# A change to a kernel

A Trainium2 kernel in Tile. Each change is traced through the code before it is run; then its result is given, and at the end why.

## The inputs

From the reference program:

~~~python
kernel_name = 'mk_gnn_preln_d1_gnn_r16_673c24'
~~~

The reference program's inputs, by name, type and shape:

~~~text
x: float32 [1024, 512]
src: int32 [16384]
dst: int32 [16384]
L0_gnn_cond: float32 [16, 256, 512]
L0_gnn_bn_w: float32 [512]
L0_gnn_bn_b: float32 [512]
L0_gnn_gcn_in_w: float32 [512, 512]
L0_gnn_gcn_in_b: float32 [512]
L0_gnn_gcn_out_w: float32 [512, 512]
L0_gnn_gcn_out_b: float32 [512]
L0_gnn_Wq: float32 [4, 512, 512]
L0_gnn_Wk: float32 [4, 512, 512]
L0_gnn_Wv: float32 [4, 512, 512]
L0_gnn_Wo: float32 [4, 512, 512]
L0_gnn_ln2_w: float32 [4, 512]
L0_gnn_ln2_b: float32 [4, 512]
L0_gnn_ln3_w: float32 [4, 512]
L0_gnn_ln3_b: float32 [4, 512]
L0_gnn_geglu_w: float32 [4, 512, 4096]
L0_gnn_geglu_b: float32 [4, 4096]
L0_gnn_ffo_w: float32 [4, 2048, 512]
L0_gnn_ffo_b: float32 [4, 512]
~~~

## The kernel

This version passes the check below. Parts that the changes do not touch are left out, as marked.

~~~python
from contextlib import ExitStack
import concourse.bass as bass
import concourse.tile as tile
from concourse import mybir
from concourse.masks import make_identity
from concourse._compat import with_exitstack
F32 = mybir.dt.float32
F16 = mybir.dt.float16
BF16 = mybir.dt.bfloat16
I32 = mybir.dt.int32
AF = mybir.ActivationFunctionType
OP = mybir.AluOpType
AX = mybir.AxisListType
P = 128
EPS = 1e-5
RSQRT_SEED = float(0x5F3759DF)
@with_exitstack
def gnn_kernel(
    ctx: ExitStack,
    tc: tile.TileContext,
    x: bass.AP,
    src: bass.AP,
# ... lines 23 to 43 left out
):
    nc = tc.nc
    N, D = x.shape
    E = src.shape[0]
    BS, M, DC = cond.shape
    L = Wq.shape[0]
    DFF = ffo_w.shape[1]
    H = 8
    DH = D // H
    NB = N // P
    KC = D // P
    HP = H // 2
    ET = E // P
    NPG = N // BS
    NG = NB
    R = DFF // D
    MB = M // P
    assert (D, DC, DH, NPG) == (512, 512, 64, 64) and M == 256
    const = ctx.enter_context(tc.tile_pool(name="const", bufs=1))
    slots = ctx.enter_context(tc.tile_pool(name="slots", bufs=36))
    work = ctx.enter_context(tc.tile_pool(name="work", bufs=10))
    hpool = ctx.enter_context(tc.tile_pool(name="hpool", bufs=1))
    rows = ctx.enter_context(tc.tile_pool(name="rows", bufs=2))
    small = ctx.enter_context(tc.tile_pool(name="small", bufs=4))
    dram = ctx.enter_context(tc.tile_pool(name="dram", bufs=1, space=bass.MemoryType.DRAM))
    psum = ctx.enter_context(tc.tile_pool(name="psum", bufs=8, space=bass.MemoryType.PSUM))
    def bank(name):
        return psum.tile([P, 512], F32, tag="bank", name=name)
    def t512(name, dtype=F32):
        return work.tile([P, 512], dtype, tag="t512", name=name)
    def slot(name):
        return slots.tile([P, 2, 512], F32, tag="slot", name=name)
    def slots_of(n, name):
        return [slot(f"{name}_{i}") for i in range(n)]
    def load_w(w2d, name):
        w = slots_of(2, name)
        for i in range(2):
            nc.sync.dma_start(
                w[i], w2d[2 * i * P:2 * (i + 1) * P, :].rearrange("(k p) f -> p k f", p=P)
            )
        return w
    def load_row(vec, offset, name):
        t = rows.tile([P, D], F32, tag="row", name=name)
        nc.sync.dma_start(
            t, bass.AP(tensor=vec.tensor, offset=vec.offset + offset, ap=[[0, P], [1, D]])
        )
        return t
    def four(t):
        return t.rearrange("p (a b) -> p a b", a=4)
    def rsqrt(var, name, eps=0.0):
        k = var.shape[1]
        def t(n, dtype=F32):
            return small.tile([P, k], dtype, tag=f"rs_{n}{k}", name=f"{n}_{name}",
                              bufs=4 if k == 1 else 2)
        v = t("v")
        nc.vector.tensor_scalar(v, var, float(eps), None, OP.add)
        half = t("half", I32)
        nc.vector.tensor_scalar(half, v.bitcast(I32), 1, None, OP.logical_shift_right)
        y = t("y")
        nc.vector.tensor_scalar(y.bitcast(I32), half, -1.0, RSQRT_SEED, OP.mult, OP.add)
        for i in range(3):
            a = t("a")
            nc.vector.scalar_tensor_tensor(a, y, -0.5, v, OP.mult, OP.mult)
            b = t("b")
            nc.vector.tensor_tensor(b, a, y, OP.mult)
            y2 = t("y")
            nc.vector.scalar_tensor_tensor(y2, b, 1.5, y, OP.add, OP.mult)
            y = y2
        return y
    def moments(xts, name):
        n = len(xts)
        mv = small.tile([P, 2 * n], F32, tag=f"mv{n}", name=f"mv_{name}", bufs=2)
        for i, xt in enumerate(xts):
            st = small.tile([P, 6], F32, tag="st", name=f"st_{name}_{i}")
            nc.vector.bn_stats(st, xt)
            nc.vector.bn_aggr(mv[:, 2 * i:2 * i + 2], st)
        return mv, rsqrt(mv.rearrange("p (n c) -> p n c", c=2)[:, :, 1], name, EPS)
    def scaled(xts, mv, rstd, name):
        xns = []
        for i, xt in enumerate(xts):
            xn = t512(f"xn_{name}_{i}")
            nc.vector.tensor_scalar(xn, xt, mv[:, 2 * i:2 * i + 1], rstd[:, i:i + 1],
                                    OP.subtract, OP.mult)
            xns.append(xn)
        return xns
    def normalised(xts, name):
        return scaled(xts, *moments(xts, name), name)
    def transposed(t, name):
        pt = bank(f"tr_{name}")
        for k in range(4):
            nc.tensor.transpose(pt[:, k * P:(k + 1) * P], t[:, k * P:(k + 1) * P], ident)
        return pt
    ident = const.tile([P, P], F32, name="ident")
    make_identity(nc, ident)
    ones = const.tile([P, 1], F32, name="ones")
    nc.vector.memset(ones, 1.0)
    cols = const.tile([P, 4 * L * KC + 2 * KC], F32, name="cols")
    gcols = const.tile([P, L * 2 * DFF // P], F32, name="gcols")
    dinv = const.tile([P, NB], F32, name="dinv")
    c_dram = dram.tile([NB, P, N], F32, name="c_dram")
    LN2W, LN2B, LN3W, LN3B = (i * L * KC for i in range(4))
    BNW = 4 * L * KC
    BNB = BNW + KC
    hall = hpool.tile([P, NB, D], F32, name="hall")
    h = [hall[:, nb, :] for nb in range(NB)]
    cond_dram = dram.tile([NG, P, 7 * 512], F32, name="cond_dram")
    def sums_of_b(t, b11, b12, b21, b22, t1, t2, t4, t_last=None):
        t.tensor_tensor(t1, b12, b11, OP.subtract)
        t.tensor_tensor(b12, b22, b12, OP.subtract)
        t.tensor_tensor(t2, b22, t1, OP.subtract)
        (t_last or t).tensor_tensor(t4, b21, t2, OP.subtract)
    def sums_of_a(t, a11, a12, a21, a22, s1, s2, s4):
        t.tensor_tensor(s1, a21, a22, OP.add)
        t.tensor_tensor(a21, a11, a21, OP.subtract)
        t.tensor_tensor(s2, s1, a11, OP.subtract)
        t.tensor_tensor(s4, a12, s2, OP.subtract)
    def halves_of(t):
        return t.rearrange("p (a b) -> p a b", a=2)
    def cond_blocks(t):
        b = [halves_of(t[i][:, j, :]) for i in range(4) for j in range(2)]
        return [b[0], b[1], b[3], b[6], b[4], b[5], b[2]]
    def prepare_cond(g):
        t = slots_of(4, f"ct_0_{g}")
        tiles = raw_conds.pop(g)
        for i, ctile in enumerate(tiles):
            pt = transposed(ctile, f"cond_{g}_{i}")
            r0 = (i % MB) * P
            to = t[i // MB].rearrange("p a (b c) -> p a b c", b=2)[:, :, :, r0:r0 + P]
            of = pt.rearrange("p (a b c) -> p a b c", a=2, b=2)
            if i % 2:
                nc.vector.tensor_copy(to, of)
            else:
                nc.scalar.copy(to, of)
        b = [t[i][:, j, :] for i in range(4) for j in range(2)]
        sums_of_b(nc.gpsimd, b[0], b[2], b[1], b[3], b[4], b[5], b[6])
        unsaved.append((g, t))
        return cond_blocks(t)
    unsaved, raw_conds = [], {}
    def fetch_cond(g):
        if g < NG:
            raw_conds[g] = [t512(f"cond_{g}_{i}") for i in range(2 * MB)]
            for i, ctile in enumerate(raw_conds[g]):
                nc.sync.dma_start(
                    ctile, cond[2 * g + i // MB, (i % MB) * P:(i % MB + 1) * P, :]
                )
    def save_conds():
        while unsaved:
            g, t = unsaved.pop()
            for i in range(4):
                to = cond_dram[g][:, 1024 * i:min(1024 * (i + 1), 3584)]
                nc.sync.dma_start(to, t[i].rearrange("p a b -> p (a b)")[:, :to.shape[1]])
    def load_cond(l, g):
        t = slots_of(4, f"ct_{l}_{g}")
        for i in range(4):
            of = cond_dram[g][:, 1024 * i:min(1024 * (i + 1), 3584)]
            nc.sync.dma_start(t[i].rearrange("p a b -> p (a b)")[:, :of.shape[1]], of)
        return cond_blocks(t)
    def next_cond(l, g):
        if g < NG:
            conds[l, g] = load_cond(l, g) if l else prepare_cond(g)
    conds = {}
    graph = ExitStack()
    gp = graph.enter_context(tc.tile_pool(name="graph", bufs=1))
    edges_i = gp.tile([ET, 2, P], I32, name="edges_i")
    nc.sync.dma_start(edges_i[:, 0, :], src.rearrange("(t p) -> t p", p=P))
    nc.scalar.dma_start(edges_i[:, 1, :], dst.rearrange("(t p) -> t p", p=P))
    xs = slots_of(NB // 2, "x")
    xb = [xs[nb // 2][:, nb % 2, :] for nb in range(NB)]
    for nb in range(NB):
        (nc.scalar if nb % 2 else nc.sync).dma_start(xb[nb], x[nb * P:(nb + 1) * P, :])
    w_in = load_w(gcn_in_w, "w_in")
    ids_f = slot("ids_f").rearrange("p a b -> p (a b)")
    nc.gpsimd.iota(ids_f, pattern=[[1, N]], base=0, channel_multiplier=0,
                   allow_small_or_imprecise_dtypes=True)
    ids = gp.tile([P, N], F16, name="ids")
    tid = gp.tile([P, 1], I32, name="tid")
    nc.gpsimd.iota(tid, pattern=[[0, 1]], base=0, channel_multiplier=1)
    n_cols = cols.shape[1]
    prow = gp.tile([n_cols, P], F32, name="prow")
    at = 0
# ... lines 224 to 229 left out
    grow = gp.tile([P, P], F32, name="grow")
    nc.gpsimd.dma_start(grow, geglu_b.rearrange("l (c p) -> (l c) p", p=P))
    WIN = 48
    AHEAD = (WIN - N // ET) // 2
    first_of = [min(max(t * (N // ET) - AHEAD, 0), N - WIN) for t in range(ET)]
    edges_f = gp.tile([ET, 3, P], F32, name="edges_f")
    nc.vector.tensor_copy(edges_f[:, 2, :], edges_i[:, 1, :])
    first = gp.tile([P, 2], F32, name="first")
# ... lines 238 to 240 left out
    part_i = gp.tile([ET, 2, P], I32, name="part_i")
    nc.vector.tensor_scalar(part_i[:, 0, :], edges_i[:, 0, :], P - 1, None, OP.bitwise_and)
    nc.vector.tensor_scalar(part_i[:, 1, :], edges_i[:, 0, :], 7, None, OP.logical_shift_right)
    high = gp.tile([ET, P], F32, name="high")
# ... lines 245 to 249 left out
    ends = gp.tile([P, 2], F32, name="ends")
    nc.vector.tensor_reduce(ends[:, 0:1], edges_f[:, 2, :], AX.X, OP.min)
    nc.vector.tensor_reduce(ends[:, 1:2], edges_f[:, 2, :], AX.X, OP.max)
    outside = gp.tile([P, 2], F32, name="outside")
    nc.vector.tensor_tensor(outside[:, 0:1], ends[:, 0:1], first[:, 0:1], OP.is_lt)
    nc.vector.tensor_tensor(outside[:, 1:2], ends[:, 1:2], first[:, 1:2], OP.is_ge)
    pe = bank("edges")
    for i in range(2):
        nc.tensor.transpose(pe[:, i * P:(i + 1) * P], edges_f[:, i, :], ident)
    pout = bank("outside")
    nc.tensor.matmul(pout[:1, :2], ones, outside, start=True, stop=True)
    pc = bank("pc")
    nc.tensor.transpose(pc[:, :n_cols], prow, ident[:n_cols, :n_cols])
    pg = bank("pg")
    nc.tensor.transpose(pg[:, :P], grow, ident)
    edges_t = gp.tile([P, 2, ET], F32, name="edges_t")
    nc.scalar.copy(edges_t, pe[:, :2 * P].rearrange("p (a b) -> p a b", a=2))
    low_t, key_t = edges_t[:, 0, :], edges_t[:, 1, :]
    n_out = gp.tile([1, 2], F32, name="n_out")
    nc.vector.tensor_copy(n_out, pout[:1, :2])
    total_out = gp.tile([1, 1], I32, name="total_out")
    nc.vector.tensor_tensor(total_out, n_out[:, 0:1], n_out[:, 1:2], OP.add)
    nc.scalar.copy(cols, pc[:, :n_cols])
    nc.scalar.copy(gcols, pg[:, :P])
    nc.scalar.copy(ids, ids_f)
    unsorted = nc.values_load(total_out, min_val=0, max_val=2 * P)
    h0T = [slots_of(2, f"h0T{i}") for i in range(2)]
    for i in range(2):
        blocks = range(4 * i, 4 * i + 4)
        for nb, xn in zip(blocks, normalised([xb[nb] for nb in blocks], f"x{i}")):
            pt = transposed(xn, f"x{nb}")
            c0 = (nb % 4) * P
            for k in range(2):
                nc.scalar.activation(h0T[i][k][:, :, c0:c0 + P], four(pt)[:, 2 * k:2 * k + 2, :],
                                     AF.Relu)
    bmv = small.tile([P, KC, 2], F32, tag="bmv", name="bmv", bufs=1)
    bst = small.tile([P, KC, 2, 6], F32, tag="bst", name="bst", bufs=1)
# ... lines 287 to 291 left out
    bvar = small.tile([P, KC], F32, tag="bvar", name="bvar", bufs=1)
    nc.vector.tensor_copy(bvar, bmv[:, :, 1])
    brs = rsqrt(bvar, "bn", EPS)
    bscale, bmean, bshift = (small.tile([P, KC], F32, tag=f"{n}", name=f"{n}", bufs=1)
                             for n in ("bscale", "bmean", "bshift"))
    nc.vector.tensor_tensor(bscale, brs, cols[:, BNW:BNW + KC], OP.mult)
    nc.vector.tensor_tensor(bmean, bmv[:, :, 0], bscale, OP.mult)
    nc.vector.tensor_tensor(bshift, cols[:, BNB:BNB + KC], bmean, OP.subtract)
    for i in range(2):
        for k in range(KC):
            hk = h0T[i][k // 2][:, k % 2, :]
            if k % 2:
                nc.vector.tensor_scalar(hk, hk, bscale[:, k:k + 1], bshift[:, k:k + 1],
                                        OP.mult, OP.add)
            else:
                nc.scalar.activation(hk, hk, AF.Identity, bias=bshift[:, k:k + 1],
                                     scale=bscale[:, k:k + 1])
    def project_block(nb, hT, w, name, hs, scale=None):
        ph = bank(f"hw_{name}_{nb}")
        c0 = (nb % 4) * P
        for k in range(KC):
            nc.tensor.matmul(ph, hT[nb // 4][k // 2][:, k % 2, c0:c0 + P],
                             w[k // 2][:, k % 2, :], start=(k == 0), stop=(k == KC - 1))
        if scale is None:
            nc.scalar.copy(hs[nb], ph)
        else:
            nc.vector.tensor_scalar(hs[nb], ph, scale[:, nb:nb + 1], None, OP.mult)
    def rows_of(name):
        pairs = slots_of(NB // 2, name)
        return [pairs[nb // 2][:, nb % 2, :] for nb in range(NB)]
    C = slots_of(NB, "c")
    by_source = [c.rearrange("p a (s n) -> p (a s) n", n=P) for c in C]
    sums_t = slot("sums_t").rearrange("p a b -> p (a b)")
    def sum_sources(d):
        nc.vector.tensor_reduce(sums_t[:, d * P:(d + 1) * P],
                                by_source[d].rearrange("p s n -> p n s"), AX.X, OP.add)
    def low_hot(t, name):
        hot = gp.tile([P, P], BF16, tag="low", name=name, bufs=6)
        nc.vector.tensor_scalar(hot, ids[:, :P], low_t[:, t:t + 1], None, OP.is_equal)
        return hot
    def touched(t):
        f = first_of[t]
        return range(f // P, (f + WIN - 1) // P + 1)
    acc, counted = {}, {}
    def count(t):
        low = low_hot(t, f"lo_{t}")
        hot = gp.tile([P, NB, WIN], BF16, tag="hot", name=f"hot_{t}", bufs=6)
        nc.vector.tensor_scalar(hot.rearrange("p s n -> p (s n)"), ids[:, :NB * WIN],
                                key_t[:, t:t + 1], None, OP.is_equal)
        for d in touched(t):
            begun = d in acc
            if not begun:
                acc[d] = [bank(f"cs_{d}_{i}") for i in range(2)]
            done = t + 1 == ET or d not in touched(t + 1)
            n0, n1 = max(first_of[t], d * P), min(first_of[t] + WIN, (d + 1) * P)
            for i in range(2):
                nc.tensor.matmul(
                    acc[d][i].rearrange("p (s n) -> p s n", n=P)[:, :, n0 - d * P:n1 - d * P],
                    low, hot[:, 4 * i:4 * i + 4, n0 - first_of[t]:n1 - first_of[t]],
                    start=not begun, stop=done, skip_group_check=True)
                if done:
                    nc.scalar.copy(C[d][:, i, :], acc[d][i])
            if done:
                counted[d] = t
        for d, when in list(counted.items()):
            if t - when >= 10 or t + 1 == ET:
                sum_sources(d)
                del counted[d]
    def count_any():
        pe = bank("edges_any")
        for i, of in enumerate((edges_f[:, 2, :], high)):
            nc.tensor.transpose(pe[:, i * P:(i + 1) * P], of, ident)
        both = slot("both")[:, :, :ET]
        nc.vector.tensor_copy(both, pe[:, :2 * P].rearrange("p (a b) -> p a b", a=2))
        masks = slot("masks").rearrange("p a (s t) -> p (a s) t", t=ET)
        for s in range(NB):
            nc.vector.tensor_scalar(masks[:, s, :], both[:, 1, :], float(s), None, OP.is_equal)
        for half in range(2):
            of = [bank(f"ca_{half}_{s}") for s in range(NB)]
            for t in range(ET):
                low = low_hot(t, f"la_{half}_{t}")
                for s in range(NB):
                    hot = gp.tile([P, 512], BF16, tag="hot", name=f"ha_{half}_{t}_{s}", bufs=6)
                    nc.vector.tensor_scalar(hot, ids[:, half * 512:(half + 1) * 512],
                                            both[:, 0, t:t + 1], masks[:, s, t:t + 1],
                                            OP.is_equal, OP.mult)
                    nc.tensor.matmul(of[s], low, hot, start=(t == 0), stop=(t == ET - 1))
            for s in range(NB):
                for q in range(4):
                    nc.scalar.copy(by_source[half * 4 + q][:, s, :], of[s][:, q * P:(q + 1) * P])
        for d in range(NB):
            sum_sources(d)
    raw_wk, raw_wv = load_w(Wk[0], "wk_0"), load_w(Wv[0], "wv_0")
    fetch_cond(0)
    fetch_cond(1)
    hs_in = rows_of("hs_in")
    for nb in range(NB):
        project_block(nb, h0T, w_in, "in", hs_in)
        for t in range(nb * ET // NB, (nb + 1) * ET // NB):
            count(t)
        if nb == NB // 2:
            next_cond(0, 0)
    with tc.If(unsorted > 0):
        count_any()
    pdeg = bank("deg")
    for d in range(NB):
        nc.tensor.matmul(pdeg[:, d:d + 1], sums_t[:, d * P:(d + 1) * P], ones,
                         start=True, stop=True, skip_group_check=True)
    deg = small.tile([P, NB], F32, tag="deg", name="deg", bufs=1)
    nc.vector.tensor_scalar(deg, pdeg[:, :NB], 1.0, None, OP.add)
    nc.vector.tensor_copy(dinv, rsqrt(deg, "deg"))
    for d in range(NB):
        nc.sync.dma_start(c_dram[d], C[d].rearrange("p a b -> p (a b)"))
    def aggregate(hs, name, emit):
        for d in range(NB):
            pa = bank(f"agg_{name}_{d}")
            for s in range(NB):
                nc.tensor.matmul(pa, by_source[d][:, s, :], hs[s],
                                 start=(s == 0), stop=(s == NB - 1))
            emit(d, pa, hs[d])
    bias_in = load_row(gcn_in_b, 0, "bias_in")
    def into_h(d, pa, own):
        nc.vector.tensor_tensor(h[d], pa, own, OP.add)
        nc.vector.scalar_tensor_tensor(h[d], h[d], dinv[:, d:d + 1], bias_in, OP.mult, OP.add)
    for nb in range(NB):
        own = hs_in[nb]
        if nb % 2:
            nc.vector.tensor_scalar(own, own, dinv[:, nb:nb + 1], None, OP.mult)
        else:
            nc.scalar.mul(own, own, dinv[:, nb:nb + 1])
    def acc_tile(name):
        return accs.tile([P, 512], F32, tag="acc", name=name)
    def norm(blocks, name):
        return dict(zip(blocks, normalised([h[nb] for nb in blocks], name)))
    def turn(xn, to_halves, c0, wcol, bcol, name, by=(0, 1)):
        pt = transposed(xn, name)
        for k in range(KC):
            to = to_halves[k // 2][:, k % 2, c0:c0 + P]
            of = pt[:, k * P:(k + 1) * P]
            w, b = cols[:, wcol + k:wcol + k + 1], cols[:, bcol + k:bcol + k + 1]
            if by[k % 2]:
                nc.vector.tensor_scalar(to, of, w, b, OP.mult, OP.add)
            else:
                nc.scalar.activation(to, of, AF.Identity, bias=b, scale=w)
    def blocks_of_w(w):
        return [w[k][:, :, d * M:(d + 1) * M] for d in range(2) for k in range(2)]
    def weight_sums(w, name):
        s = slots_of(2, name)
        blk = blocks_of_w(w)
        s1, s2, s4 = (halves_of(s[i // 2][:, i % 2, :]) for i in range(3))
        sums_of_a(nc.gpsimd, *blk, s1, s2, s4)
        return [blk[0], blk[1], s4, blk[3], s1, s2, blk[2]]
    def multiply(to, left, right, cols_of, start):
        for n, (l0, l1, r0, r1) in enumerate(cols_of):
            at = to if len(cols_of) == 1 else to[:, n * (r1 - r0):(n + 1) * (r1 - r0)]
            for k in range(2):
                nc.tensor.matmul(at, left[:, k, l0:l1], right[:, k, r0:r1],
                                 start=start and n == 0 and k == 0,
                                 stop=n == len(cols_of) - 1 and k == 1, skip_group_check=True)
    def seven(name, product, c11, c12, c21, c22, s1=None):
        b, c, d = (bank(f"{n}_{name}") for n in ("pb", "pc", "pd"))
        begun = s1 is not None
        if not begun:
            a = bank(f"pa_{name}")
            product(0, a, True)
            s1 = acc_tile(f"s1_{name}")
            nc.scalar.copy(s1, a)
        product(5, b, True)
        u2 = acc_tile(f"u2_{name}")
        nc.vector.tensor_tensor(u2, b, s1, OP.add)
        product(6, c, True)
        u3 = acc_tile(f"u3_{name}")
        nc.vector.tensor_tensor(u3, c, u2, OP.add)
        product(4, d, True)
        nc.vector.tensor_tensor(c22, halves_of(d), halves_of(u3), OP.add)
        if not begun:
            product(1, a, False)
            nc.scalar.copy(c11, halves_of(a))
        product(3, c, False)
        nc.vector.tensor_tensor(c21, halves_of(c), halves_of(u2), OP.add)
        product(2, d, False)
        nc.vector.tensor_tensor(c12, halves_of(d), halves_of(u2), OP.add)
    def blocks_out(t):
        return [t[d][:, :, b * M:(b + 1) * M] for d in range(2) for b in range(2)]
    def of_k(w, right):
        return lambda i, to, start: multiply(
            to, w[i], right[i], [(c * P, (c + 1) * P, 0, M) for c in range(2)], start)
    def of_v(w, right):
        return lambda i, to, start: multiply(
            to, right[i], w[i], [(c * P, (c + 1) * P, 0, M) for c in range(2)], start)
    def kv(l, g, wk, wv, between=lambda: None, begun=None):
        right = conds.pop((l, g))
        if begun is None:
            kT, v, s1 = slots_of(2, f"kT_{l}_{g}"), slots_of(2, f"v_{l}_{g}"), (None, None)
        else:
            kT, v, s1 = begun
        k11, k12, k21, k22 = blocks_out(kT)
        v11, v21, v12, v22 = blocks_out(v)
        seven(f"k_{l}_{g}", of_k(wk, right), k11, k12, k21, k22, s1[0])
        between()
        seven(f"v_{l}_{g}", of_v(wv, right), v11, v12, v21, v22, s1[1])
        return kT, v
    def begin_kv(l, g, wk, wv):
        right = conds[l, g]
        kT, v = slots_of(2, f"kT_{l}_{g}"), slots_of(2, f"v_{l}_{g}")
        firsts = slot(f"s1_{l}_{g}")
        s1 = [firsts[:, i, :] for i in range(2)]
        a = [bank(f"pa_{x}_{l}_{g}") for x in "kv"]
        of = [of_k(blocks_of_w(wk), right), of_v(blocks_of_w(wv), right)]
        for i in range(2):
            of[i](0, a[i], True)
            nc.scalar.copy(s1[i], a[i])
        for i in range(2):
            of[i](1, a[i], False)
            nc.scalar.copy(blocks_out((kT, v)[i])[0], halves_of(a[i]))
        return kT, v, s1
    def scores(l, g, qT, kT):
        c0 = (g % 4) * P
        probs = []
        banks = [bank(f"sc_{l}_{g}_{u}") for u in range(4)]
        for c2 in range(2):
            for a in range(2):
                for j in range(2):
                    pj = slice(j * DH, (j + 1) * DH)
                    for b in range(2):
                        nc.tensor.matmul(
                            banks[2 * c2 + j][b * NPG:(b + 1) * NPG, a * M:(a + 1) * M],
                            qT[g // 4][c2][pj, a, c0 + b * NPG:c0 + (b + 1) * NPG],
                            kT[c2][pj, a, b * M:(b + 1) * M], start=True, stop=True)
        for u in range(4):
            ps3 = banks[u].rearrange("p (a m) -> p a m", a=2)
            nmax = small.tile([P, 2], F32, tag="nmax", name=f"nmax_{l}_{g}_{u}")
            nc.vector.tensor_reduce(nmax, ps3, AX.X, OP.max, negate=True)
            pr = t512(f"pr_{l}_{g}_{u}")
            pr3 = pr.rearrange("p (a m) -> p a m", a=2)
            tot = small.tile([P, 2], F32, tag="tot", name=f"tot_{l}_{g}_{u}")
            for a in range(2):
                nc.scalar.activation(pr3[:, a, :], ps3[:, a, :], AF.Exp,
                                     bias=nmax[:, a:a + 1], accum_out=tot[:, a:a + 1])
            inv = small.tile([P, 2], F32, tag="inv", name=f"inv_{l}_{g}_{u}")
            nc.vector.reciprocal(inv, tot)
            for a in range(2):
                nc.vector.tensor_scalar(pr3[:, a, :], pr3[:, a, :], inv[:, a:a + 1], None, OP.mult)
            probs.append(pr)
        return probs
    def mix(l, g, probs, v, between=lambda: None):
        oT = t512(f"oT_{l}_{g}")
        po = bank(f"po_{l}_{g}")
# ... lines 540 to 552 left out
        last = None
# ... lines 554 to 571 left out
    def attn_out(l, g, oT, wo):
        pw = bank(f"pw_{l}_{g}")
        for c in range(HP):
            nc.tensor.matmul(pw, oT[:, c * P:(c + 1) * P], wo[c // 2][:, c % 2, :],
                             start=(c == 0), stop=(c == HP - 1))
        nc.vector.tensor_tensor(h[g], pw, h[g], OP.add)
    def order7(blk, s1, s2, s4):
        return [blk[0], blk[1], s4, blk[3], s1, s2, blk[2]]
    def load_geglu(l, r):
        return [load_w(geglu_w[l][:, r * D:(r + 1) * D], f"wval_{l}_{r}"),
                load_w(geglu_w[l][:, DFF + r * D:DFF + (r + 1) * D], f"wgate_{l}_{r}")]
    def load_out(l, r):
        return load_w(ffo_w[l][r * D:(r + 1) * D, :], f"wff_{l}_{r}")
    def geglu_weights(l, r, wval, wgate):
        s = slots_of(3, f"ges_{l}_{r}")
        sums_of_a(nc.gpsimd, *wval, *wgate, *s)
        return order7([*wval, *wgate], *s)
    def out_weights(t, l, r, wff):
        s = slots_of(2, f"wffs_{l}_{r}")
        b11, b12, b21, b22 = (wff[k][:, :, d * M:(d + 1) * M] for k in range(2) for d in range(2))
        t1, t2, t4 = (halves_of(s[i // 2][:, i % 2, :]) for i in range(3))
        sums_of_b(t, b11, b12, b21, b22, t1, t2, t4)
        return [b11, b21, b22, t4, t1, t2, b12]
    class Quad:
        def __init__(self, l, r, c, left, right, fT):
            self.n, self.c, self.fT = f"{l}_{r}_{c}", c, fT
            self.cv = l * 2 * DFF // P + r * KC + c
            self.left, self.right = left, right
        def product(self, i, to, start):
            multiply(to, self.left[i], self.right[i],
                     [(self.c * P, (self.c + 1) * P, 0, 512)], start)
        def first(self):
            self.a = bank(f"ga_{self.n}")
            self.product(0, self.a, True)
            self.s1 = acc_tile(f"gs1_{self.n}")
            nc.scalar.copy(self.s1, self.a)
        def second(self):
            self.product(1, self.a, False)
        def gate(self, pre, name):
            cg = self.cv + DFF // P
            nc.scalar.activation(pre, pre, AF.Gelu, bias=gcols[:, cg:cg + 1])
        def rest(self):
# ... lines 614 to 634 left out
            return lambda: nc.vector.scalar_tensor_tensor(f0, self.a, bias, g0, OP.add, OP.mult)
    def quads_of(l, r, left, right):
        fT = [slots_of(2, f"fT_{l}_{r}_{i}") for i in range(2)]
        return fT, slots_of(3, f"fs_{l}_{r}"), [Quad(l, r, c, left, right, fT) for c in range(KC)]
    def geglu(quads, fT, s, begun, beside=lambda c: None):
        for c, q in enumerate(quads):
            if not begun:
# ... lines 642 to 656 left out
        return order7([*fT[0], *fT[1]], *s)
    def ffn_out(l, r, s, left, right, last):
        n = f"{l}_{r}_{s}"
        t = nc.vector if last else nc.gpsimd
        a, b, c, d = (bank(f"{x}_{n}") for x in ("fa", "fb", "fc", "fd"))
        h11, h12, h21, h22 = (hall[:, 4 * i + 2 * s:4 * i + 2 * s + 2, j * M:(j + 1) * M]
                              for i in range(2) for j in range(2))
        def product(i, to, start):
            multiply(to, left[i], right[i],
                     [((2 * s + q) * P, (2 * s + q + 1) * P, 0, M) for q in range(2)], start)
        product(0, a, True)
        s1 = acc_tile(f"fs1_{n}")
        nc.scalar.copy(s1, a)
        product(6, c, True)
        s7 = acc_tile(f"fs7_{n}")
        nc.scalar.copy(s7, c)
        product(4, d, True)
        nc.vector.tensor_tensor(h22, halves_of(d), h22, OP.add)
        product(5, b, True)
        u2 = acc_tile(f"fu2_{n}")
        nc.vector.tensor_tensor(u2, b, s1, OP.add)
        t.tensor_tensor(h21, halves_of(u2), h21, OP.add)
        t.tensor_tensor(h12, halves_of(u2), h12, OP.add)
        t.tensor_tensor(s7, s7, u2, OP.add)
        t.tensor_tensor(h22, halves_of(s7), h22, OP.add)
        product(1, a, False)
        nc.vector.tensor_tensor(h11, halves_of(a), h11, OP.add)
        product(3, c, False)
        nc.vector.tensor_tensor(h21, halves_of(c), h21, OP.add)
        product(2, d, False)
        nc.vector.tensor_tensor(h12, halves_of(d), h12, OP.add)
    xns = {}
    def into_h_and_norm(d, pa, own):
        into_h(d, pa, own)
        xns.update(norm([d], f"ln2_0_{d}"))
        if d == 1:
            next_cond(0, 1)
        if d >= 2:
            turn_first(0, [d - 2])
    def turn_first(l, blocks):
        for nb in blocks:
            xn, c0 = xns.pop(nb), nb % 4 * P
            if l < L:
                turn(xn, lnT[nb // 4], c0, LN2W + l * KC, LN2B + l * KC, f"ln2_{l}_{nb}")
            else:
                pt = transposed(xn, f"hT_{nb}")
                for k in range(2):
                    nc.scalar.copy(lnT[nb // 4][k][:, :, c0:c0 + P],
                                   four(pt)[:, 2 * k:2 * k + 2, :])
    lnT = [slots_of(2, f"ln2T_0_{i}") for i in range(2)]
    begun = begin_kv(0, 0, raw_wk, raw_wv)
    aggregate(hs_in, "in", into_h_and_norm)
    graph.close()
    accs = ctx.enter_context(tc.tile_pool(name="accs", bufs=6))
    def load_rest(l):
        return (load_w(Wq[l], f"wq_{l}"), load_w(Wo[l], f"wo_{l}"),
                load_row(ffo_b, l * D, f"ffb_{l}"))
    def load_projections(l):
        wk, wv = load_w(Wk[l], f"wk_{l}"), load_w(Wv[l], f"wv_{l}")
        wk, wv = weight_sums(wk, f"wks_{l}"), weight_sums(wv, f"wvs_{l}")
        next_cond(l, 0)
        return (wk, wv, *load_rest(l))
    def load_last():
        w = load_w(gcn_out_w, "w_out")
        bias = load_row(gcn_out_b, 0, "bias_out")
        again = slots_of(NB, "ce")
        for d in range(NB):
            by_source[d] = again[d].rearrange("p a (s n) -> p (a s) n", n=P)
            nc.sync.dma_start(again[d].rearrange("p a b -> p (a b)"), c_dram[d])
        return w, bias
    projections = (weight_sums(raw_wk, "wks_0"), weight_sums(raw_wv, "wvs_0"), *load_rest(0))
    left_to_turn = [NB - 2, NB - 1]
    for l in range(L):
        wk, wv, wq, wo, ffb = projections
        kv_next = kv(l, 0, wk, wv, begun=begun)
        begun = None
        turn_first(l, left_to_turn)
        if l:
            next_cond(l, 1)
        qT = []
        for i in range(2):
            qt = slots_of(2, f"qT_{l}_{i}")
            for c in range(HP):
                pq = bank(f"pq_{l}_{i}_{c}")
                for k in range(KC):
                    nc.tensor.matmul(pq, wq[k // 2][:, k % 2, c * P:(c + 1) * P],
                                     lnT[i][k // 2][:, k % 2, :],
                                     start=(k == 0), stop=(k == KC - 1))
# ... lines 745 to 748 left out
        right = [ln3T[0][0], ln3T[0][1], ln3T[1][1], ln3S[2], ln3S[0], ln3S[1], ln3T[1][0]]
        def ln3_norm(nb):
            ln3_scale(nb, moments([h[nb]], f"ln3_{l}_{nb}"))
        def ln3_scale(nb, of):
            xns[nb], = scaled([h[nb]], *of, f"ln3_{l}_{nb}")
            nc.gpsimd.tensor_tensor(h[nb], h[nb], ffb, OP.add)
        def ln3_turn(nb, by=(0, 1)):
            turn(xns.pop(nb), ln3T[nb // 4], nb % 4 * P, LN3W + l * KC, LN3B + l * KC,
                 f"ln3_{l}_{nb}", by)
        def ln3_sums(t, nb):
            c0 = nb % 4 * P
            of = [ln3T[i][k][:, :, c0:c0 + P] for k in range(2) for i in range(2)]
            sums_of_b(t, *of, *(x[:, :, c0:c0 + P] for x in ln3S), nc.gpsimd)
# ... lines 762 to 785 left out
        kT, v = kv_next
# ... lines 787 to 802 left out
        ln3_sums(nc.vector, g)
        last = l == L - 1
        lnT = None
        base, fetched = [], {}
        def fetch_x(nb):
            fetched[nb] = t512(f"x_again_{nb}")
            nc.sync.dma_start(fetched[nb], x[nb * P:(nb + 1) * P, :])
        def base_of(nb):
            if not base:
                base.extend(rows_of("base"))
                fetch_x(0)
            if nb + 1 < NB:
                fetch_x(nb + 1)
            xt = fetched.pop(nb)
            xn, = normalised([xt], f"again_{nb}")
            nc.vector.scalar_tensor_tensor(base[nb], xn, 0.0, xt, OP.max, OP.add)
        def after_set(which):
            if last:
                xns.update({nb: h[nb] for nb in which})
            else:
                for i in range(0, len(which), 2):
                    xns.update(norm(which[i:i + 2], f"ln2_{l + 1}_{which[i]}"))
        for r in range(R):
            if r:
                wff = out_weights(nc.gpsimd, l, r, raw_out)
            else:
                raw_out = load_out(l, 0)
            if r + 1 < R:
                raw = load_geglu(l, r + 1)
            if r:
                fT, fS, quads = quads_of(l, r, left, right)
                beside = lambda c: None
                if last and r >= R - 2:
                    beside = lambda c: base_of(4 * (r - R + 2) + c)
            else:
                wff = []
                beside = lambda c: wff.extend(
                    out_weights(nc.vector, l, 0, raw_out) if c == 2 else [])
            fT = geglu(quads, fT, fS, not r, beside)
            if r + 1 < R:
                raw_out = load_out(l, r + 1)
                left = geglu_weights(l, r + 1, *raw)
                for s in range(2):
                    ffn_out(l, r, s, fT, wff, False)
            else:
                lnT = [slots_of(2, f"ln2T_{l + 1}_{i}") for i in range(2)]
                if last:
                    w_out, bias_out = load_last()
                else:
                    projections = load_projections(l + 1)
                ffn_out(l, r, 0, fT, wff, True)
                after_set([0, 1, 4, 5])
                ffn_out(l, r, 1, fT, wff, True)
                turn_first(l + 1, [0, 1, 4, 5])
                left_to_turn = [2, 3, 6, 7]
                after_set(left_to_turn)
    turn_first(L, left_to_turn)
    def into_out(d, pa, own):
        nc.gpsimd.tensor_tensor(base[d], base[d], bias_out, OP.add)
        ot = t512(f"ot_{d}")
        nc.vector.tensor_tensor(ot, pa, own, OP.add)
        nc.vector.scalar_tensor_tensor(ot, ot, dinv[:, d:d + 1], base[d], OP.mult, OP.add)
        nc.sync.dma_start(out[d * P:(d + 1) * P, :], ot)
    hs_out = rows_of("hs_out")
    for nb in range(NB):
        project_block(nb, lnT, w_out, "out", hs_out, dinv)
    aggregate(hs_out, "out", into_out)
_INS = [
# ... lines 871 to 876 left out
def kernel(**inputs):
# ... lines 878 to 883 left out
    arrays, args = {}, []
    for name in _INS:
        a = _np.ascontiguousarray(inputs[name])
        arrays[f"in_{name}_dram"] = a
        args.append(
            nc.dram_tensor(
# ... lines 890 to 893 left out
    args.append(
        nc.dram_tensor("out_0_dram", shape, _mybir.dt.float32, kind="ExternalOutput").ap()
# ... lines 896 to 901 left out
~~~

## The check

Each version is built for the chip and then run in the instruction-level simulator with its race detector on. The run must end, and the outputs must be finite and agree with the reference within bounds. A version can fail by a data race, a semaphore race, a deadlock, NaN or inf, wrong values, a read of memory that it has not written, or a refusal by the build. The simulator fills memory that was never written with NaN and refuses most reads of bytes that still belong to an earlier tile. Tile gives a tile its slot at its first write; tiles of one tag take their slots in the order in which the code first writes them, while other ready work may be reordered; a deadlock over slots is found when the kernel is built.

## Change 1, to the kernel above

~~~diff
--- before.py
+++ after.py
@@ -202,6 +202,37 @@
         if g < NG:
             conds[l, g] = load_cond(l, g) if l else prepare_cond(g)
     conds = {}
+    def blocks_of_w(w):
+        return [w[k][:, :, d * M:(d + 1) * M] for d in range(2) for k in range(2)]
+    def multiply(to, left, right, cols_of, start):
+        for n, (l0, l1, r0, r1) in enumerate(cols_of):
+            at = to if len(cols_of) == 1 else to[:, n * (r1 - r0):(n + 1) * (r1 - r0)]
+            for k in range(2):
+                nc.tensor.matmul(at, left[:, k, l0:l1], right[:, k, r0:r1],
+                                 start=start and n == 0 and k == 0,
+                                 stop=n == len(cols_of) - 1 and k == 1, skip_group_check=True)
+    def blocks_out(t):
+        return [t[d][:, :, b * M:(b + 1) * M] for d in range(2) for b in range(2)]
+    def of_k(w, right):
+        return lambda i, to, start: multiply(
+            to, w[i], right[i], [(c * P, (c + 1) * P, 0, M) for c in range(2)], start)
+    def of_v(w, right):
+        return lambda i, to, start: multiply(
+            to, right[i], w[i], [(c * P, (c + 1) * P, 0, M) for c in range(2)], start)
+    def begin_kv(l, g, wk, wv):
+        right = conds[l, g]
+        kT, v = slots_of(2, f"kT_{l}_{g}"), slots_of(2, f"v_{l}_{g}")
+        firsts = slot(f"s1_{l}_{g}")
+        s1 = [firsts[:, i, :] for i in range(2)]
+        a = [bank(f"pa_{x}_{l}_{g}") for x in "kv"]
+        of = [of_k(blocks_of_w(wk), right), of_v(blocks_of_w(wv), right)]
+        for i in range(2):
+            of[i](0, a[i], True)
+            nc.scalar.copy(s1[i], a[i])
+        for i in range(2):
+            of[i](1, a[i], False)
+            nc.scalar.copy(blocks_out((kT, v)[i])[0], halves_of(a[i]))
+        return kT, v, s1
     graph = ExitStack()
     gp = graph.enter_context(tc.tile_pool(name="graph", bufs=1))
     edges_i = gp.tile([ET, 2, P], I32, name="edges_i")
@@ -265,6 +296,8 @@
     edges_t = gp.tile([P, 2, ET], F32, name="edges_t")
     nc.scalar.copy(edges_t, pe[:, :2 * P].rearrange("p (a b) -> p a b", a=2))
     low_t, key_t = edges_t[:, 0, :], edges_t[:, 1, :]
+    minus_low = gp.tile([P, ET], F32, name="minus_low")
+    nc.scalar.mul(minus_low, pe[:, :P], -1.0)
     n_out = gp.tile([1, 2], F32, name="n_out")
     nc.vector.tensor_copy(n_out, pout[:1, :2])
     total_out = gp.tile([1, 1], I32, name="total_out")
@@ -306,56 +339,69 @@
             else:
                 nc.scalar.activation(hk, hk, AF.Identity, bias=bshift[:, k:k + 1],
                                      scale=bscale[:, k:k + 1])
-    def project_block(nb, hT, w, name, hs, scale=None):
+    def project_steps(nb, hT, w, name, hs, scale=None):
         ph = bank(f"hw_{name}_{nb}")
         c0 = (nb % 4) * P
         for k in range(KC):
             nc.tensor.matmul(ph, hT[nb // 4][k // 2][:, k % 2, c0:c0 + P],
-                             w[k // 2][:, k % 2, :], start=(k == 0), stop=(k == KC - 1))
+                             w[k // 2][:, k % 2, :], start=(k == 0), stop=(k == KC - 1),
+                             skip_group_check=True)
+            yield
         if scale is None:
             nc.scalar.copy(hs[nb], ph)
         else:
             nc.vector.tensor_scalar(hs[nb], ph, scale[:, nb:nb + 1], None, OP.mult)
+    def project_block(*args):
+        for _ in project_steps(*args):
+            pass
     def rows_of(name):
         pairs = slots_of(NB // 2, name)
         return [pairs[nb // 2][:, nb % 2, :] for nb in range(NB)]
     C = slots_of(NB, "c")
     by_source = [c.rearrange("p a (s n) -> p (a s) n", n=P) for c in C]
     sums_t = slot("sums_t").rearrange("p a b -> p (a b)")
-    def sum_sources(d):
+    def degrees(d):
         nc.vector.tensor_reduce(sums_t[:, d * P:(d + 1) * P],
                                 by_source[d].rearrange("p s n -> p n s"), AX.X, OP.add)
     def low_hot(t, name):
         hot = gp.tile([P, P], BF16, tag="low", name=name, bufs=6)
         nc.vector.tensor_scalar(hot, ids[:, :P], low_t[:, t:t + 1], None, OP.is_equal)
         return hot
+    def low_hots(t, n):
+        off = gp.tile([P, n, P], BF16, tag="off", name=f"off_{t}", bufs=2)
+        for i in range(n):
+            nc.scalar.activation(off[:, i, :], ids[:, :P], AF.Abs, bias=minus_low[:, t + i:t + i + 1])
+        nc.scalar.activation(off, off, AF.Relu, bias=1.0, scale=-1.0)
+        return [off[:, i, :] for i in range(n)]
+    HALF = P // 2
+    acc, counted, lows = {}, {}, {}
     def touched(t):
         f = first_of[t]
-        return range(f // P, (f + WIN - 1) // P + 1)
-    acc, counted = {}, {}
+        return range(f // HALF, (f + WIN - 1) // HALF + 1)
     def count(t):
-        low = low_hot(t, f"lo_{t}")
-        hot = gp.tile([P, NB, WIN], BF16, tag="hot", name=f"hot_{t}", bufs=6)
+        if t % 8 == 0:
+            lows.update(zip(range(t + 4, t + 8), low_hots(t + 4, 4)))
+        low = lows.pop(t) if t in lows else low_hot(t, f"lo_{t}")
+        hot = gp.tile([P, NB, WIN], BF16, tag="hot", name=f"hot_{t}", bufs=10)
         nc.vector.tensor_scalar(hot.rearrange("p s n -> p (s n)"), ids[:, :NB * WIN],
                                 key_t[:, t:t + 1], None, OP.is_equal)
-        for d in touched(t):
-            begun = d in acc
+        for j in touched(t):
+            begun = j in acc
             if not begun:
-                acc[d] = [bank(f"cs_{d}_{i}") for i in range(2)]
-            done = t + 1 == ET or d not in touched(t + 1)
-            n0, n1 = max(first_of[t], d * P), min(first_of[t] + WIN, (d + 1) * P)
-            for i in range(2):
-                nc.tensor.matmul(
-                    acc[d][i].rearrange("p (s n) -> p s n", n=P)[:, :, n0 - d * P:n1 - d * P],
-                    low, hot[:, 4 * i:4 * i + 4, n0 - first_of[t]:n1 - first_of[t]],
-                    start=not begun, stop=done, skip_group_check=True)
-                if done:
-                    nc.scalar.copy(C[d][:, i, :], acc[d][i])
+                acc[j] = bank(f"cs_{j}")
+            done = t + 1 == ET or j not in touched(t + 1)
+            n0, n1 = max(first_of[t], j * HALF), min(first_of[t] + WIN, (j + 1) * HALF)
+            to = acc[j].rearrange("p (s n) -> p s n", n=HALF)
+            nc.tensor.matmul(to[:, :, n0 - j * HALF:n1 - j * HALF],
+                             low, hot[:, :, n0 - first_of[t]:n1 - first_of[t]],
+                             start=not begun, stop=done, skip_group_check=True)
             if done:
-                counted[d] = t
+                nc.scalar.copy(by_source[j // 2][:, :, j % 2 * HALF:(j % 2 + 1) * HALF], to)
+                if j % 2:
+                    counted[j // 2] = t
         for d, when in list(counted.items()):
-            if t - when >= 10 or t + 1 == ET:
-                sum_sources(d)
+            if t - when >= 8:
+                degrees(d)
                 del counted[d]
     def count_any():
         pe = bank("edges_any")
@@ -366,31 +412,42 @@
         masks = slot("masks").rearrange("p a (s t) -> p (a s) t", t=ET)
         for s in range(NB):
             nc.vector.tensor_scalar(masks[:, s, :], both[:, 1, :], float(s), None, OP.is_equal)
-        for half in range(2):
-            of = [bank(f"ca_{half}_{s}") for s in range(NB)]
+        for quarter in range(4):
+            of = [bank(f"ca_{quarter}_{s}") for s in range(4)]
+            n0 = quarter * 2 * P
             for t in range(ET):
-                low = low_hot(t, f"la_{half}_{t}")
-                for s in range(NB):
-                    hot = gp.tile([P, 512], BF16, tag="hot", name=f"ha_{half}_{t}_{s}", bufs=6)
-                    nc.vector.tensor_scalar(hot, ids[:, half * 512:(half + 1) * 512],
-                                            both[:, 0, t:t + 1], masks[:, s, t:t + 1],
-                                            OP.is_equal, OP.mult)
-                    nc.tensor.matmul(of[s], low, hot, start=(t == 0), stop=(t == ET - 1))
-            for s in range(NB):
-                for q in range(4):
-                    nc.scalar.copy(by_source[half * 4 + q][:, s, :], of[s][:, q * P:(q + 1) * P])
+                low = low_hot(t, f"la_{quarter}_{t}")
+                for s in range(4):
+                    hot = t512(f"ha_{quarter}_{t}_{s}", BF16).rearrange("p (a n) -> p a n", a=2)
+                    for i in range(2):
+                        nc.vector.tensor_scalar(hot[:, i, :], ids[:, n0:n0 + 2 * P],
+                                                both[:, 0, t:t + 1],
+                                                masks[:, 2 * s + i, t:t + 1],
+                                                OP.is_equal, OP.mult)
+                    nc.tensor.matmul(of[s], low, hot.rearrange("p a n -> p (a n)"),
+                                     start=(t == 0), stop=(t == ET - 1))
+            for s in range(4):
+                for i in range(2):
+                    for q in range(2):
+                        nc.scalar.copy(by_source[2 * quarter + q][:, 2 * s + i, :],
+                                       of[s][:, (2 * i + q) * P:(2 * i + q + 1) * P])
         for d in range(NB):
-            sum_sources(d)
+            degrees(d)
     raw_wk, raw_wv = load_w(Wk[0], "wk_0"), load_w(Wv[0], "wv_0")
     fetch_cond(0)
     fetch_cond(1)
     hs_in = rows_of("hs_in")
-    for nb in range(NB):
-        project_block(nb, h0T, w_in, "in", hs_in)
-        for t in range(nb * ET // NB, (nb + 1) * ET // NB):
-            count(t)
-        if nb == NB // 2:
+    steps = (step for nb in range(NB) for step in project_steps(nb, h0T, w_in, "in", hs_in))
+    for t in range(ET):
+        if t % (ET // (NB * KC)) == 0:
+            next(steps)
+        count(t)
+        if t == ET // 2:
             next_cond(0, 0)
+    for _ in steps:
+        pass
+    for d in counted:
+        degrees(d)
     with tc.If(unsorted > 0):
         count_any()
     pdeg = bank("deg")
@@ -402,6 +459,8 @@
     nc.vector.tensor_copy(dinv, rsqrt(deg, "deg"))
     for d in range(NB):
         nc.sync.dma_start(c_dram[d], C[d].rearrange("p a b -> p (a b)"))
+    begun = begin_kv(0, 0, raw_wk, raw_wv)
+    next_cond(0, 1)
     def aggregate(hs, name, emit):
         for d in range(NB):
             pa = bank(f"agg_{name}_{d}")
@@ -433,21 +492,12 @@
                 nc.vector.tensor_scalar(to, of, w, b, OP.mult, OP.add)
             else:
                 nc.scalar.activation(to, of, AF.Identity, bias=b, scale=w)
-    def blocks_of_w(w):
-        return [w[k][:, :, d * M:(d + 1) * M] for d in range(2) for k in range(2)]
     def weight_sums(w, name):
         s = slots_of(2, name)
         blk = blocks_of_w(w)
         s1, s2, s4 = (halves_of(s[i // 2][:, i % 2, :]) for i in range(3))
         sums_of_a(nc.gpsimd, *blk, s1, s2, s4)
         return [blk[0], blk[1], s4, blk[3], s1, s2, blk[2]]
-    def multiply(to, left, right, cols_of, start):
-        for n, (l0, l1, r0, r1) in enumerate(cols_of):
-            at = to if len(cols_of) == 1 else to[:, n * (r1 - r0):(n + 1) * (r1 - r0)]
-            for k in range(2):
-                nc.tensor.matmul(at, left[:, k, l0:l1], right[:, k, r0:r1],
-                                 start=start and n == 0 and k == 0,
-                                 stop=n == len(cols_of) - 1 and k == 1, skip_group_check=True)
     def seven(name, product, c11, c12, c21, c22, s1=None):
         b, c, d = (bank(f"{n}_{name}") for n in ("pb", "pc", "pd"))
         begun = s1 is not None
@@ -471,14 +521,6 @@
         nc.vector.tensor_tensor(c21, halves_of(c), halves_of(u2), OP.add)
         product(2, d, False)
         nc.vector.tensor_tensor(c12, halves_of(d), halves_of(u2), OP.add)
-    def blocks_out(t):
-        return [t[d][:, :, b * M:(b + 1) * M] for d in range(2) for b in range(2)]
-    def of_k(w, right):
-        return lambda i, to, start: multiply(
-            to, w[i], right[i], [(c * P, (c + 1) * P, 0, M) for c in range(2)], start)
-    def of_v(w, right):
-        return lambda i, to, start: multiply(
-            to, right[i], w[i], [(c * P, (c + 1) * P, 0, M) for c in range(2)], start)
     def kv(l, g, wk, wv, between=lambda: None, begun=None):
         right = conds.pop((l, g))
         if begun is None:
@@ -491,20 +533,6 @@
         between()
         seven(f"v_{l}_{g}", of_v(wv, right), v11, v12, v21, v22, s1[1])
         return kT, v
-    def begin_kv(l, g, wk, wv):
-        right = conds[l, g]
-        kT, v = slots_of(2, f"kT_{l}_{g}"), slots_of(2, f"v_{l}_{g}")
-        firsts = slot(f"s1_{l}_{g}")
-        s1 = [firsts[:, i, :] for i in range(2)]
-        a = [bank(f"pa_{x}_{l}_{g}") for x in "kv"]
-        of = [of_k(blocks_of_w(wk), right), of_v(blocks_of_w(wv), right)]
-        for i in range(2):
-            of[i](0, a[i], True)
-            nc.scalar.copy(s1[i], a[i])
-        for i in range(2):
-            of[i](1, a[i], False)
-            nc.scalar.copy(blocks_out((kT, v)[i])[0], halves_of(a[i]))
-        return kT, v, s1
     def scores(l, g, qT, kT):
         c0 = (g % 4) * P
         probs = []
@@ -689,10 +717,12 @@
     def into_h_and_norm(d, pa, own):
         into_h(d, pa, own)
         xns.update(norm([d], f"ln2_0_{d}"))
-        if d == 1:
-            next_cond(0, 1)
         if d >= 2:
             turn_first(0, [d - 2])
+    def ready_first(l, blocks):
+        for i in range(0, len(blocks), 2):
+            pair = blocks[i:i + 2]
+            xns.update({nb: h[nb] for nb in pair} if l == L else norm(pair, f"ln2_{l}_{pair[0]}"))
     def turn_first(l, blocks):
         for nb in blocks:
             xn, c0 = xns.pop(nb), nb % 4 * P
@@ -704,7 +734,6 @@
                     nc.scalar.copy(lnT[nb // 4][k][:, :, c0:c0 + P],
                                    four(pt)[:, 2 * k:2 * k + 2, :])
     lnT = [slots_of(2, f"ln2T_0_{i}") for i in range(2)]
-    begun = begin_kv(0, 0, raw_wk, raw_wv)
     aggregate(hs_in, "in", into_h_and_norm)
     graph.close()
     accs = ctx.enter_context(tc.tile_pool(name="accs", bufs=6))
@@ -728,7 +757,7 @@
     left_to_turn = [NB - 2, NB - 1]
     for l in range(L):
         wk, wv, wq, wo, ffb = projections
-        kv_next = kv(l, 0, wk, wv, begun=begun)
+        kv_next = kv(l, 0, wk, wv, lambda: ready_first(l, left_to_turn[2:]) if l else None, begun)
         begun = None
         turn_first(l, left_to_turn)
         if l:
@@ -808,20 +837,11 @@
             fetched[nb] = t512(f"x_again_{nb}")
             nc.sync.dma_start(fetched[nb], x[nb * P:(nb + 1) * P, :])
         def base_of(nb):
-            if not base:
-                base.extend(rows_of("base"))
-                fetch_x(0)
             if nb + 1 < NB:
                 fetch_x(nb + 1)
             xt = fetched.pop(nb)
             xn, = normalised([xt], f"again_{nb}")
             nc.vector.scalar_tensor_tensor(base[nb], xn, 0.0, xt, OP.max, OP.add)
-        def after_set(which):
-            if last:
-                xns.update({nb: h[nb] for nb in which})
-            else:
-                for i in range(0, len(which), 2):
-                    xns.update(norm(which[i:i + 2], f"ln2_{l + 1}_{which[i]}"))
         for r in range(R):
             if r:
                 wff = out_weights(nc.gpsimd, l, r, raw_out)
@@ -835,6 +855,9 @@
                 if last and r >= R - 2:
                     beside = lambda c: base_of(4 * (r - R + 2) + c)
             else:
+                if last:
+                    base.extend(rows_of("base"))
+                    fetch_x(0)
                 wff = []
                 beside = lambda c: wff.extend(
                     out_weights(nc.vector, l, 0, raw_out) if c == 2 else [])
@@ -851,11 +874,12 @@
                 else:
                     projections = load_projections(l + 1)
                 ffn_out(l, r, 0, fT, wff, True)
-                after_set([0, 1, 4, 5])
+                ready_first(l + 1, [0, 1, 4, 5])
                 ffn_out(l, r, 1, fT, wff, True)
                 turn_first(l + 1, [0, 1, 4, 5])
                 left_to_turn = [2, 3, 6, 7]
-                after_set(left_to_turn)
+                ready_first(l + 1, left_to_turn[:2])
+    ready_first(L, left_to_turn[2:])
     turn_first(L, left_to_turn)
     def into_out(d, pa, own):
         nc.gpsimd.tensor_tensor(base[d], base[d], bias_out, OP.add)
~~~

### Trace

1. Hunks in order.
 - Helpers `blocks_of_w` to `begin_kv` move above the graph section.
 - `minus_low` [P, ET] is new in `gp`, read from bank `pe`.
 - `project_block` becomes the generator `project_steps`.
 - `low_hots` adds tag `off` (2 bufs). `count` uses one bank per 64 destinations, and `hot` goes to 10 bufs.
 - `count_any` goes by quarters, with `t512` tiles.
 - The loop is rebuilt over t, with `degrees` for leftovers.
 - `begin_kv` and `next_cond(0, 1)` move before `aggregate`.
 - `after_set` becomes `ready_first`, part of it inside `kv`.
 - `base` and `fetch_x(0)` move to r == 0.

2. Constants. `N` = 1024 and `NB` = 8, since `hot` takes 4·2 source blocks and `ids` covers two 512 halves. The `pe[:, :2 * P]` view into [P, 2, ET] gives `ET` = 128. Then `N // ET` = 8, `AHEAD` = 20, and `first_of[t]` is 8t−20 clamped to 0..976.

3. Moved helpers. They use `M`, `P`, `slots_of`, `bank`, `halves_of` and `conds`. `conds` is bound just above, and it is read only at call time. No name is missing.

4. `minus_low`. `pe[:, :P]` is the transpose of `edges_f[:, 0, :]`, the same values as `low_t`. `AF.Abs` with bias −low gives |id−low|, at most 127, exact in bf16. Then `AF.Relu, bias=1.0, scale=-1.0` gives 1 at zero and 0 at one or more: the same one-hot as `is_equal`. Both run on ScalarE, and the in-place pass covers all four [P, 128] slices after they are written; Tile tracks that dependency. The Trainium skill allows immediate scale and bias on an ACTIVATE and lists abs and relu as filler in every table set.

5. Is every `low` defined? t=0 stores 4..7 and computes 0..3 by `low_hot`. t=8 stores 12..15. t=120 stores 124..127, and column 127 is the last. `off` has two buffers: the third, at t=16, needs the tile of 4..7, whose last reader is t=7. No wait cycle.

6. Counting, by hand.
 - t=0: f=0, `touched` = {0}, `to[:, :, 0:48]` with `hot[:, :, 0:48]`, 8·48 = 384 columns, `start` true.
 - t=5: f=20, touches {0, 1}. For j=1, n0=64 and n1=68, so `to[:, :, 0:4]` takes `hot[:, :, 44:48]`.
 - t=10: f=60; t=11 has f=68, so j=0 is done at t=10.
 - t=127: f=976, j=15, columns 16..63, done.
 Each bank is 8·64 fp32 = 2 KiB exactly.

7. Does a narrow first write with `start` leave columns unset or lose sums? Each j has its own bank and one `start`. By the Trainium skill's PSUM page, `first_mm` clears the whole bank's bits, and later matmuls overwrite where a bit is clear and add where it is set. Windows advance by 8 with width 48, so all 64 columns are met. j is contiguous in t, so `acc` is never reopened.

8. Copy out: `by_source[j // 2][:, :, j % 2 * HALF:...]` is [P, 8, 64], matching `to`. Odd j finishes after even j, since the window moves right, so `counted[j // 2]` is set when both halves are written. d=6 (j=13) is done at t=114 and reduced at 122. d=7 is counted at t=127 and left for `for d in counted: degrees(d)`. Every `sums_t` block is written before `pdeg`.

9. Generator. 128 // 32 = 4, so `next(steps)` runs at t = 0, 4, ..., 124: 32 matmuls. The copy of block nb comes at t = 16(nb+1), and block 7's in `for _ in steps`. Live banks: one `ph`, at most two `acc`, and at t=64 transposes that are drained by copies. Eight banks suffice. Interleaved accumulation groups lie in different banks. `project_block(nb, lnT, w_out, "out", hs_out, dinv)` forwards all arguments.

10. `count_any`. `of[s]` holds sources 2s and 2s+1, each over 256 destinations from n0 = 256·quarter. The copy source (2i+q)·P goes to block 2·quarter+q, row 2s+i: correct. Two quarters hold at most 8 banks. Could `t512` starve? Ten buffers, and `raw_conds[1]` holds 4 through the `If`; `raw_conds[0]` is consumed at t=64. Six remain for `ha`, each released by its matmul.

11. Slots under the earlier `begin_kv` and `next_cond(0, 1)`: C 8, `hs_in` 4, raw weights 4, `ct_0_0` 4, kT+v+s1 5, `ct_0_1` 4, `lnT` 4 = 33 of 36. During counting: x 4, w_in 2, ids_f 1, h0T 4, C 8, sums 1, raw 4, hs_in 4, ct 4 = 32. `begin_kv` still precedes the in-place `weight_sums`, and `conds[0, 0]` is written at t=64.

12. Space, graph phase, bytes per partition with 32-byte padding.
 - slots 147456, work 20480, hall 16384, rows 4096.
 - const about 1376 (L=4).
 - small, printed tags: rsqrt 1600, mv 192, st 128, batch-norm and deg 384, softmax 384 = 2688.
 - graph: 8896 fixed including `minus_low`, low 1536, off 2048, hot 7680 = 20160.
 The total is 212640 against about 208 KiB. It fits, by about 200 bytes; moving `count_any`'s wide tiles to `t512` is what keeps `hot` at 768 bytes. Tiles in the left-out lines could matter, but none is shown. Later `accs` (12288) replaces graph, which is smaller.

13. `ready_first`. In a non-last layer, [0,1,4,5] is normalised and turned, then [2,3]. The next `kv` calls `ready_first(l, [6, 7])` between its products, before `turn_first(l, left_to_turn)` pops 2,3,6,7. For l=0 the lambda returns None, and blocks 6 and 7 come from `into_h_and_norm`. For the last layer, `ready_first(L, left_to_turn[2:])` precedes `turn_first(L, ...)`. No printed write to h[6] or h[7] falls between. No KeyError and no stale value.

14. `base`. At r == 0 only tile objects are made, since a slot comes at the first write. `fetch_x(0)` does hold one `t512` buffer until `base_of(0)` at r = R−2. The tile is ready, but its readers include the first write of a later `t512`, `xn`; one of ten is lost for a while. `geglu` and `rest` are partly left out, so their own `t512` use cannot be counted; at r ≥ R−2 they already ran beside two fetched tiles.

15. Weighing. No printed line yields a race, a missing write or a slot cycle, and the index arithmetic agrees throughout. The riskiest new access is the per-half strided accumulation with a partial `start`; one bank per j with `start=not begun` closes it. The residual risk is the thin SBUF margin. The forecast is that the version passes.

Verdict before the run: it passes the check (chance of passing: 86 in 100).

### Result

The version deadlocked.

~~~text
DeadlockException: Deadlock detected!
Tile ffb_1_14497 (needed by I-14498, InstDMACopy from kernel.py::87) is waiting for a slot of tag 'row' of pool 'rows' (bufs=2); all of that tag's slots are held by bias_in_10662, ffb_0_11082.
Tile ha_0_0_0_1261 (needed by I-1240, BassTileConditionalBlock from kernel.py::451) is waiting for a slot of tag 't512' of pool 'work' (bufs=10); only 4 of that tag's slots are held (by cond_1_0_410, cond_1_1_411, cond_1_2_412, cond_1_3_413), but this control-flow block can't start until as many are free as its body uses.
If the tiles on a line above must be live at the same time, raise bufs= for their tag or give some of them another tag.
  line 921, in kernel: with _tile.TileContext(nc) as tc:
~~~

## Trying a fix

The second line of the message is the root. `count_any` now takes `ha` tiles from `t512`: 4 quarters x 128 values of t x 4 = 2048 tiles, enough to cycle through all 10 buffers. The `If` block starts only when as many are free as its body uses. `cond_1_0` to `cond_1_3` hold 4, and their readers come from `next_cond(0, 1)`, which stands after the block. Step 10 counted six free buffers as enough. The `rows` line follows from this: `bias_in` is read only after the block, so `ffb_1` waits. While `count_any` draws its 2048 `ha` tiles from `t512`, a repair must leave no other `t512` tile live across the block. Preparing cond 1 just before it does so and keeps the early fetch; a separate wide tag would exceed the spare bytes of step 12.

~~~diff
--- before.py
+++ after.py
@@ -449,4 +449,5 @@
     for d in counted:
         degrees(d)
+    next_cond(0, 1)
     with tc.If(unsorted > 0):
         count_any()
@@ -461,5 +462,4 @@
         nc.sync.dma_start(c_dram[d], C[d].rearrange("p a b -> p (a b)"))
     begun = begin_kv(0, 0, raw_wk, raw_wv)
-    next_cond(0, 1)
     def aggregate(hs, name, emit):
         for d in range(NB):
~~~

The transposes of cond 1 now precede the block and release its four buffers, so all ten `t512` slots can be free. At the block, C 8, `sums_t` 1, `hs_in` 4, raw weights 4 and two `ct` sets 8 make 25 of 36 slots, leaving 11 for `both` and `masks`. The transpose banks are drained by copies that need nothing later. No space is added. The thin SBUF margin and a fault hidden in left-out lines remain the risks. Chance of passing: 87 in 100.

The patched version passed the check.

The pass confirms that reading cond 1 before the block clears the deadlock and that no second fault that the check can find was hidden; the `row` line went with it. It was not run on a chip. The patch cures the fault for the check and keeps the change. It gives up running the block ahead of these transposes, and holds four more slots across it. Calling `fetch_cond(1)` after the block is another place, untested, at the early fetch's expense.

## Why change 1 failed

A conditional block is scheduled as one unit: what its body needs of a tag must be free before it starts. The readers of cond 1 cannot be moved ahead of it: each transpose writes a new `bank` tile, and tiles of that tag are first written in code order, after those of the body. The message states the rule; `with tc.If(unsorted > 0)` makes it apply. Before the change the same fetched tiles lived across the block, but the body drew its wide tiles from pool `gp`, tag `hot`, so the two never met.

On a chip. The build stops while the instructions are being ordered, so no program exists and nothing reaches a chip.

The trace in hindsight. Step 10 met the right place, but closed with "each released by its matmul". That assumed that buffers inside the `If` recycle as in straight code, where one free buffer would do. The printed code gave the counts and showed that the other four are read only after the block. Step 15's claim that no printed line yields a slot cycle fell with it.

Step 11 omitted `both` and `masks`, which `count_any` draws after the counting loop; even added to its 32 they make 34 of 36, so slots were not the fault.

Step 12's sum adds up.

To carry over. When a tile inside a `tc.If` body is moved to a shared tag, count that tag's buffers held across the block by tiles whose readers come after it. As many buffers as the body uses, at most the tag's `bufs`, must be free or already held by the body's own tiles before the block starts, even if fewer would do in straight code.
